# A change to a kernel

A Trainium2 kernel in raw Bass. Each change is traced through the code before it is run; then its result is given, and at the end why.

## The kernel

This version passes the check below. Parts that the changes do not touch are left out, as marked.

~~~python
from contextlib import ExitStack
import concourse.bass as bass
from concourse import mybir
F32 = mybir.dt.float32
F32R = mybir.dt.float32r
BF16 = mybir.dt.bfloat16
ALU = mybir.AluOpType
ACT = mybir.ActivationFunctionType
AX = mybir.AxisListType
P = 128
BATCH = 2
NQ = 1024
NS = 2048
DIM = 512
HEADS = 16
DHEAD = 64
HALF = DHEAD // 2
INNER = HEADS * DHEAD
KT = DIM // P
CH = 512
CT = CH // P
QCH = BATCH * NQ // CH
CCH = BATCH * NS // CH
QUADS = HEADS // 4
PAIRS = HEADS // 2
ALLPAIRS = BATCH * PAIRS
STEPS = NS // P
OT = INNER // P
SUM_ROWS = P // 4
EPS = 1e-5
# ... lines 31 to 33 left out
INT8_MAX = 127.0
ROUND = 12582912.0
def flamingo_kernel(
# ... lines 37 to 43 left out
    sin_t: bass.AP,
    affines: bass.AP,
    wq: bass.AP,
    wkv: bass.AP,
# ... lines 48 to 53 stand in the diff
    k_scr = nc.dram_tensor("k_scr", (BATCH, QUADS, 4, P, NS), F32, kind="Internal").ap()
    v_scr = nc.dram_tensor("v_scr", (BATCH * NS, INNER), F32, kind="Internal").ap()
# ... lines 56 to 61 stand in the diff
        ident = sb("ident", [P, P])
        ident_bf = sb("ident_bf", [P, P], BF16)
        ones = sb("ones", [P, P])
        eps_col = sb("eps_col", [P, 1])
        gates = sb("gates", [P, 2])
        gate_tanh = sb("gate_tanh", [P, 2])
        with ExitStack() as early:
            esb, _, _ = tools(nc, early)
            w_stage = esb("w_stage", [P, 2, 2048])
            raw = esb("raw", [P, 2, CT, DIM])
            tok = esb("tok", [P, KT, CH])
        k_st = [sb("k_st0", [P, 2, NS], F32R)]
        q_st = [sb("q_st0", [P, 2, NQ], F32R)]
        v_st = [sb("v_st0", [P, STEPS, P])]
        o_raw = sb("o_raw", [P, NQ])
# ... lines 77 to 82 stand in the diff
                    for half in range(2):
                        row = a * DHEAD + half * HALF
                        sp.dma_start(k_st[slot][row:row + HALF, part, :].bitcast(F32),
                                     k_scr[b, quad, 2 * part + half, bass.ds((j + a) * HALF, HALF), :]
                                     ).then_inc(kqv_in[slot], 16)
            sp.dma_start(q_st[slot][:, :, :].bitcast(F32),
                         q_scr[b, bass.ds(pair * P, P), :, :]).then_inc(kqv_in[slot], 16)
            sp.dma_start(v_st[slot][:, :, :],
# ... lines 91 to 112 stand in the diff
        self.o_hi = sb("o_hi", [P, 2, OT, P], F32R)
        self.wo_hi = sb("wo_hi", [P, OT, DIM], F32R)
        self.wo_lo = sb("wo_lo", [P, OT, DIM], F32R)
        self.rhs_qt = sb("rhs_qt", [P, KT, DIM], BF16)
        self.scale_row = sb("scale_row", [P, DIM])
        self.bo_gated = sb("bo_gated", [P, DIM])
        self.o_raw = o_raw
        self.o_out = o_out
        self.recip = sb("recip", [P, NQ])
        self.sum_row = sb("sum_row", [P, CH])
        self.sum_sq = sb("sum_sq", [P, 2, 4, CH // P])
        self.sum_both = sb("sum_both", [P, 2, 2, CH // P])
# ... lines 125 to 130 stand in the diff
        self.sum_joined = sem("sum_joined")
        self.rec_made = sem("rec_made")
        self.rec_stored = [sem(f"rec_stored{i}") for i in range(2)]
        self.rec_in = [sem(f"rec_in{i}") for i in range(2)]
        self.o_copied = sem("o_copied")
        self.o_made = sem("o_made")
        self.o_stored = [sem(f"o_stored{i}") for i in range(2)]
class PairEnds:
    def __init__(self, late, sum_scr, rec_scr, o_scr):
        self.late, self.sum_scr, self.rec_scr, self.o_scr = late, sum_scr, rec_scr, o_scr
    def store_sums(self, sp, n, half):
        late = self.late
        sp.wait_ge(late.sum_copied, 2 * n + half + 1)
        sp.dma_start(self.sum_scr[n, half], late.sum_row[0:P:SUM_ROWS, :]).then_inc(late.sum_stored, 16)
    def load_sums(self, sp, n, half):
        late = self.late
# ... lines 147 to 150 left out
        late = self.late
# ... lines 152 to 155 left out
        late = self.late
# ... lines 157 to 161 left out
        late = self.late
# ... lines 163 to 167 left out
        late = self.late
# ... lines 169 to 177 left out
        late = self.late
# ... lines 179 to 185 left out
def tools(nc, ctx):
    def sb(name, shape, dt=F32):
        return ctx.enter_context(nc.sbuf_tensor(name, shape, dt))
    def ps(name, shape, dt=F32):
        return ctx.enter_context(nc.psum_tensor(name, shape, dt))
    def sem(name):
        return ctx.enter_context(nc.semaphore(name))
    return sb, ps, sem
def split_product(pe, acc, stationary, moving, waits=((), (), ())):
    terms = [(s, m) for a, b in ((0, 0), (1, 0), (0, 1))
             for s, m in zip(stationary[a], moving[b], strict=True)]
    for n, (s, m) in enumerate(terms):
        if n % KT == 0:
            for sem, value in waits[n // KT]:
# ... lines 200 to 208 stand in the diff
    moments = sb("moments", [P, CT, 6])
    spacer = sb("spacer", [P, 1])
# ... lines 211 to 220 left out
    with ExitStack() as latents_only:
        lsb, _, _ = tools(nc, latents_only)
# ... lines 223 to 232 left out
    k_lo = sb("k_lo", [P, 2, 2, CH], F32R)
    wkv_lo = sb("wkv_lo", [P, KT, 2 * INNER], F32R)
# ... lines 235 to 240 stand in the diff
    consts_set = sem("consts_set")
    ident_set = sem("ident_set")
# ... lines 243 to 270 left out
    ctx_rstd_made = sem("ctx_rstd_made")
    stat_stored = sem("stat_stored")
# ... lines 273 to 278 stand in the diff
    tok_lo_made = sem("tok_lo_made")
    q_summed = sem("q_summed")
# ... lines 281 to 308 left out
    block = ctx.enter_context(nc.Block())
    @block.sync
    def _(sp):
# ... lines 312 to 344 left out
        def load_stage(w):
# ... lines 346 to 357 left out
            else:
                row = (w - 2) * P
                for k in range(2):
                    sp.dma_start(w_stage[:, s, k * INNER:(k + 1) * INNER],
                                 wkv[row:row + P, k * INNER:(k + 1) * INNER]).then_inc(stage_in[s], 16)
        def store_q(n, m):
            g = MT * n + m
            s = g % QSLOT
            b, c0 = n * CH // NQ, n * CH % NQ
            for part, made, t in ((0, q_hi_made, q_hi), (1, q_lo_made, q_lo)):
# ... lines 368 to 373 stand in the diff
            sp.dma_start(raw[:, 0, t, :], x[t * P:(t + 1) * P, :]).then_inc(front_in[t], 16)
        load_stage(0)
        sp.dma_start(gains[:, :, :], affines).then_inc(gains_in, 16)
# ... lines 377 to 380 left out
        for n in range(QCH):
            for m in range(MT):
                store_q(n, m)
                if m == 0 and n + 2 < QCH:
                    load_chunk(n + 2, n % 2, chunk_rows(n + 2))
                if m == 0 and n + 2 >= QCH:
# ... lines 387 to 394 stand in the diff
                    load_rope(m // 2 - 1, m // 2 - 1, (m // 2 - 1) * CH)
        def store_v(c, t, tok0):
            sp.wait_ge(v_copied, CT * c + t + 1)
            sp.dma_start(v_scr[bass.ds(tok0 + t * P, P), :], v_out[:, t, :]).then_inc(v_stored[t], 16)
        def store_k(c, quad, b, s0, part):
            s = quad % 2
            made, t = ((k_hi_made, k_hi), (k_lo_made, k_lo))[part]
            sp.wait_ge(made, QUADS * c + quad + 1)
            for half in range(2):
                sp.dma_start(k_scr[b, quad, 2 * part + half, :, bass.ds(s0, CH)],
# ... lines 405 to 410 stand in the diff
                    store_k(c, j, b, s0, 0)
                    if order[order.index(("k", j)) + 1][0] == "k":
# ... lines 413 to 415 left out
                before = order[order.index(("v", j)) - 1]
                if before[0] == "k":
# ... lines 418 to 423 stand in the diff
            if ahead:
                load_rope(c + 2, slot, sp.snap(((c + 2) % 4) * CH))
# ... lines 426 to 429 left out
        for s in range(QSLOT):
            sp.wait_ge(q_stored[s], 32 * QCH * MT // QSLOT)
        for s in range(CT):
            sp.wait_ge(v_stored[s], 16 * (CCH - 2))
        for s in range(2):
# ... lines 435 to 440 stand in the diff
            sp.wait_ge(q_stored[s], 32 * QCH * MT // QSLOT)
        for s in range(2):
            sp.wait_ge(k_stored[s], 64 * CCH * QUADS // 2)
    @block.gpsimd
    def _(pool):
        pool.memset(ident[:, :], 0.0).then_inc(consts_set, 1)
        pool.memset(ident_bf[:, :], 0.0).then_inc(consts_set, 1)
        pool.memset(ones[:, :], 1.0).then_inc(consts_set, 1)
        pool.memset(eps_col[:, :], EPS).then_inc(consts_set, 1)
        pool.memset(eps_sq[:, :], EPS * EPS).then_inc(consts_set, 1)
        pool.wait_ge(consts_set, 5)
        for m in (ident, ident_bf):
            pool.affine_select(out=m[:, :], in_=m[:, :], compare_op=ALU.not_equal, fill=1.0, base=0,
                               pattern=[[-1, P]], channel_multiplier=1).then_inc(ident_set, 1)
        def split_wkv(w):
            pool.wait_ge(w_hi_made, w + 1)
            k = w - 2
            pool.tensor_tensor(wkv_lo[:, k, :], w_stage[:, w % WST, :], wkv_hi[:, k, :].bitcast(F32),
                               ALU.subtract).then_inc(wkv_lo_made, 1)
        for w in range(2, 6):
            split_wkv(w)
    @block.scalar
    def _(act):
# ... lines 464 to 471 left out
        def sqrt(n, part=CHUNK):
            tiles, _, meanvar_made, std_made, _, _ = part
            twice = isinstance(n, int) and n < QCH
            act.wait_ge(meanvar_made, turns_before(n, part) + 1)
            act.activation(std[:, tiles], meanvar[:, tiles, 1], ACT.Sqrt, bias=(eps_sq if twice else eps_col)[:, 0:1],
                           scale=1.0 + EPS if twice else 1.0).then_inc(std_made, 1)
        def affine(n):
# ... lines 479 to 481 left out
            for k in range(KT):
                act.wait_ge(turned, KT * n + k + 1)
                act.activation(tok[:, k, :], turn_ps[:, k, :], ACT.Identity, bias=gains[:, which + 1, k:k + 1],
                               scale=gains[:, which, k:k + 1]).then_inc(affine_made, 1)
# ... lines 486 to 488 left out
        def affine_columns(c, slot):
            act.wait_ge(scaled, c + 1)
# ... lines 491 to 496 stand in the diff
        act.dma_start(gates[:, 0:1], g_xattn.broadcast_to((P, 1))).then_inc(gates_in, 16)
        act.dma_start(gates[:, 1:2], g_ffn.broadcast_to((P, 1))).then_inc(gates_in, 16)
        act.wait_ge(consts_set, 5)
        act.activation(warm[:, 0:1], eps_col[:, :], ACT.Sqrt)
        for part in SINGLE:
# ... lines 502 to 506 left out
        for n in range(QCH):
            for m in range(MT):
# ... lines 509 to 512 left out
                act.activation(q_hi[:, g % QSLOT, :], proj_ps[:, g % 4, :], ACT.Copy).then_inc(q_hi_made, 1)
# ... lines 514 to 517 left out
                if m == 6 and n + 2 == QCH:
                    sqrt_rows(0, 0)
                if m == (4 if n == 0 else 3) and n + 1 < QCH:
# ... lines 521 to 526 stand in the diff
            if ahead:
                sqrt_rows(c + 1, 1 - slot)
            for what, j in order:
                if what == "k":
                    if isinstance(c, int) and c == 0 and j == 0:
                        act.wait_ge(q_summed, QCH * MT)
                        for s in range(QSLOT):
                            act.wait_ge(q_stored[s], 32 * QCH * MT // QSLOT)
                    act.wait_ge(k_summed, QUADS * c + j + 1)
# ... lines 536 to 541 stand in the diff
                act.wait_ge(v_summed, CT * c + j + 1)
                if not (isinstance(c, int) and c == 0):
                    act.wait_ge(v_stored[j], 16 * c)
                act.activation(v_out[:, j, :], banks(what, j, order), ACT.Copy).then_inc(v_copied, 1)
# ... lines 546 to 554 left out
    def _(dve):
        def measure(n, slot, part=CHUNK):
            tiles, moments_made, meanvar_made, _, _, _ = part
# ... lines 558 to 569 left out
        def normalise(n, slot, part=CHUNK):
# ... lines 571 to 578 left out
        def measure_rows(c, slot):
            dve.wait_ge(raw_in[0], 16 * (c + QCH // 2))
# ... lines 581 to 590 left out
        def invert_rows(c, slot):
            dve.wait_ge(ctx_std_made, c + 1)
            dve.reciprocal(stat[:, slot, 1, :], std[:, :]).then_inc(ctx_rstd_made, 1)
        def normalise_columns(c, slot):
            spread = [rows[:, slot, f:f + 1, :].broadcast_to((P, KT, CH)) for f in range(2)]
            dve.wait_ge(ctok_in[slot], 16 * (c // 2 + 1))
            dve.wait_ge(rows_in[slot], 32 * (c // 2 + 1))
# ... lines 598 to 603 stand in the diff
                part = slice(half * KT // 2, (half + 1) * KT // 2)
                dve.wait_ge(affine_made, KT * n + part.stop)
                last = dve.tensor_copy(tok_hi[:, slot, part, :], source[:, part, :])
            last.then_inc(tok_hi_made, 1)
            dve.wait_ge(tok_hi_made, n + 1)
            dve.tensor_tensor(tok_lo[:, slot, :, :], source[:, :, :], tok_hi[:, slot, :, :].bitcast(F32),
                              ALU.subtract).then_inc(tok_lo_made, 1)
        def wq_rest(w):
            dve.wait_ge(w_hi_made, w + 1)
            dve.tensor_tensor(wq_lo[:, w, :, :], w_stage[:, w, :].rearrange("p (t c) -> p t c", c=WQ_COLS),
                              wq_hi[:, w, :, :].bitcast(F32), ALU.subtract).then_inc(w_lo_made, 1)
        for i, part in enumerate(SINGLE):
# ... lines 616 to 623 left out
        for n in range(QCH):
            slot = (n + 1) % 2
            for m in range(MT):
                g = MT * n + m
                dve.wait_ge(q_hi_made, g + 1)
                dve.tensor_tensor(q_lo[:, g % QSLOT, :], proj_ps[:, g % 4, :],
                                  q_hi[:, g % QSLOT, :].bitcast(F32), ALU.subtract).then_inc(q_lo_made, 1)
                if (n, m) == (0, 0):
                    normalise(1, 1)
                if m == 5 and n + 2 < QCH:
# ... lines 634 to 639 stand in the diff
                    invert_rows(0, 0)
                if m == 1 and n + 1 == QCH:
# ... lines 642 to 644 left out
        def context_chunk(c, slot, ahead):
# ... lines 646 to 648 left out
            for j in range(QUADS):
# ... lines 650 to 652 left out
                for f, made in ((0, k_cos), (1, k_sin)):
                    last = dve.tensor_tensor(made[:, :, :], k_raw[:, s, :, :],
# ... lines 655 to 659 left out
                dve.tensor_tensor(k_rot[:, s, 0, :], k_cos[:, 0, :], k_sin[:, 1, :], ALU.subtract).then_inc(k_rotated, 1)
                dve.tensor_tensor(k_rot[:, s, 1, :], k_cos[:, 1, :], k_sin[:, 0, :], ALU.add).then_inc(k_rotated, 1)
# ... lines 662 to 666 left out
                dve.tensor_tensor(k_lo[:, s, :, :], k_rot[:, s, :, :], k_hi[:, s, :, :].bitcast(F32),
# ... lines 668 to 673 stand in the diff
                    tok_split(c + QCH + 1, 1 - slot, ctok[1 - slot])
# ... lines 675 to 680 left out
    def _(pe):
        def turn(n, slot):
            pe.wait_ge(normed, n)
            for k in range(KT):
# ... lines 685 to 688 left out
                last.then_inc(turned, 1)
# ... lines 690 to 720 left out
        def context_chunk(c, slot, ahead, order=IN_TURN):
# ... lines 722 to 748 left out
        with pe.Fori(0, CCH // 2 - 1) as i:
# ... lines 750 to 757 stand in the diff
    BATCHES = UNITS // BATCH_UNITS
    HALF_BATCHES = BATCHES // 2
    BANKS = 3
    ADDS = 2 * HALF_BATCHES - 1
    k_st.append(sb("k_st1", [P, 2, NS], F32R))
    q_st.append(sb("q_st1", [P, 2, NQ], F32R))
# ... lines 764 to 778 stand in the diff
    added = sem("added")
# ... lines 780 to 799 stand in the diff
        body(0, 0)
        body(1, 1)
        with eng.Fori(1, ALLPAIRS // 2 - 1) as i:
# ... lines 803 to 806 left out
    block = ctx.enter_context(nc.Block())
    @block.sync
    def _(sp):
        def load(n, slot, b, pair):
            quad, j = sp.snap(pair // 2), sp.snap((pair % 2) * 2)
            if not first(n, 2):
                sp.wait_ge(valued, BATCHES * (n - 1))
            load_pair(sp, slot, b, quad, j, pair)
        def after(n, where, before, loading=None):
            ends.store_sums(sp, n, 0)
            ends.load_sums(sp, n, 0)
            if before is not None:
                ends.store_output(sp, n - 1, 1, *before)
            ends.store_reciprocals(sp, n, 0)
            ends.load_reciprocals(sp, n, 0)
            if loading is not None:
                load(n + 2, *loading)
            ends.store_sums(sp, n, 1)
            ends.load_sums(sp, n, 1)
# ... lines 826 to 844 stand in the diff
                here, last, ahead = [(sp.snap((n + d) // PAIRS), sp.snap((n + d) % PAIRS)) for d in (0, -1, 2)]
                after(n, here, last, (slot,) + ahead)
        n = ALLPAIRS - 2
        after(n, (BATCH - 1, PAIRS - 2), (BATCH - 1, PAIRS - 3))
        for half in range(2):
            sp.wait_ge(late.o_stored[half], 16 * PAIRS)
        for t in range(2):
            sp.dma_start(late.o_in[:, t, :, :],
                         o_scr[0, :, t * P:(t + 1) * P].rearrange("(k p) n -> p k n", p=P)).then_inc(late.o_loaded[t], 16)
# ... lines 854 to 857 left out
    def _(pe):
        def scores(n, slot, b):
            if b == 0:
                pe.wait_ge(kqv_in[slot], KQV * (n // 2 + 1))
            for u in range(b * BATCH_UNITS, (b + 1) * BATCH_UNITS):
# ... lines 863 to 868 left out
                for t, (k_part, q_part) in enumerate(TERMS):
                    for a in range(2):
                        rows = slice(a * DHEAD, (a + 1) * DHEAD)
# ... lines 872 to 874 left out
        def values(n, slot, b):
# ... lines 876 to 878 left out
            for i in range(BATCH_UNITS):
                s = (b * BATCH_UNITS + i) % STEPS
                for a in range(2):
                    rows = slice(a * DHEAD, (a + 1) * DHEAD)
                    last = pe.matmul(value_ps[rows, :], v_st[slot][:, s, rows], prob[:, b % 2, i, a * CH:(a + 1) * CH],
                                     start=(s == 0), stop=(s == STEPS - 1))
            last.then_inc(valued, 1)
        def sums(n, half):
# ... lines 887 to 917 stand in the diff
                if b >= 1:
                    values(n, slot, b - 1)
                elif not first(n):
                    values(n - 1, 1 - slot, BATCHES - 1)
                if b == 1 and not first(n):
# ... lines 923 to 932 stand in the diff
    @block.scalar
    def _(act):
# ... lines 935 to 942 left out
        def copy_values(n, half):
# ... lines 944 to 946 left out
            act.activation(late.o_raw[:, half * CH:(half + 1) * CH], value_ps[:, :], ACT.Copy).then_inc(late.o_copied, 1)
        def copy_sums(n, half):
            act.wait_ge(summed, 2 * n + half + 1)
# ... lines 950 to 958 stand in the diff
                    copy_values(n - 1, 1)
                if b == HALF_BATCHES + 1:
                    copy_values(n, 0)
                if b == 2 and not first(n):
# ... lines 963 to 982 stand in the diff
        copy_values(ALLPAIRS - 1, 1)
# ... lines 984 to 1013 stand in the diff
            dve.tensor_scalar(tile, tile, CLIP_LOW, CLIP_HIGH, ALU.max, ALU.min).then_inc(clipped, 1)
        def add_probs(n, b):
            half, part = divmod(b, HALF_BATCHES)
# ... lines 1017 to 1020 left out
            if part == 0:
                if not first(n):
                    dve.wait_ge(summed, 2 * (n - 1) + half + 1)
                dve.tensor_tensor(total, halves[0], halves[1], ALU.add).then_inc(added, 1)
                return
            for j in range(2):
                dve.wait_ge(added, before + j)
                dve.tensor_tensor(total, total, halves[j], ALU.add).then_inc(added, 1)
        def pair(n, slot):
            for b in range(BATCHES):
                clip(n, b)
                add_probs(n, b)
                if b == 7 and not (isinstance(n, int) and n == ALLPAIRS - 1):
                    ends.reciprocals(dve, n, 0)
                if b == 1 and not first(n):
                    ends.normalise(dve, n - 1, 0)
                if b == 3 and not first(n):
# ... lines 1038 to 1056 stand in the diff
    TPB = NQ // P
    DEPTH = 5
    PEELED = TPB
    LAST = ALLPAIRS - 1
# ... lines 1061 to 1103 left out
    def first(t, k=1):
        return isinstance(t, int) and t < k
# ... lines 1106 to 1119 left out
    block = ctx.enter_context(nc.Block())
    @block.sync
    def _(sp):
        def load_x(t, s, row):
            if not first(t, 2):
                sp.wait_ge(biased, t - 1)
            sp.dma_start(x_in[:, s, :], x[bass.ds(row, P), :]).then_inc(x_loaded[s], 16)
        def turn(t, slots):
            b, col, row = sp.snap(t // TPB), sp.snap((t % TPB) * P), sp.snap((t - 1) * P)
            s = slots[0]
            if there(t) and not first(t, 2):
                sp.wait_ge(o_lo_made, t - 1)
                sp.dma_start(late.o_in[:, s, :, :],
                             o_scr[b, :, bass.ds(col, P)].rearrange("(k p) n -> p k n", p=P)
                             ).then_inc(late.o_loaded[s], 16)
            if there(t - 1):
                load_x(t - 1, slots[1], row)
            if isinstance(t, int) and t == 1:
                ends.store_sums(sp, LAST, 1)
            if isinstance(t, int) and t == 2:
                ends.load_sums(sp, LAST, 1)
            if isinstance(t, int) and t in (4, 5):
                for half in range(2):
                    (ends.store_reciprocals if t == 4 else ends.load_reciprocals)(sp, LAST, half)
            if isinstance(t, int) and t == TPB - 1:
                for half in range(2):
                    ends.store_output(sp, LAST, half, BATCH - 1, PAIRS - 1)
                for half in range(2):
                    sp.wait_ge(late.o_stored[half], 16 * ALLPAIRS)
        all_turns(sp, turn)
        for s in range(2):
            sp.wait_ge(res_stored[s], 16 * TILES // 2)
    @block.tensor
    def _(pe):
        def turn(t, slots):
            terms = []
            if there(t - 1):
# ... lines 1157 to 1160 left out
                terms = [(o[:, s, k, :], w[:, k, :]) for o, w in
                         ((late.o_hi, late.wo_hi), (late.o_hi, late.wo_lo), (o_lo, late.wo_hi)) for k in range(OT)]
            def attend(part):
# ... lines 1164 to 1169 stand in the diff
                s = slots[3]
                pe.wait_ge(int_made, t - 2)
                if not first(t - 3, 2):
# ... lines 1173 to 1176 left out
            if terms:
                pe.wait_ge(o_lo_made, t)
                attend(range(2 * OT, 3 * OT)).then_inc(attended, 1)
# ... lines 1180 to 1189 left out
    def _(act):
        def turn(t, slots):
            if there(t) and not first(t):
                s = slots[0]
                act.wait_ge(late.o_loaded[s], 16 * (t // 2 + 1))
                if not first(t, 2):
                    act.wait_ge(attended, t - 1)
                act.activation(late.o_hi[:, s, :, :], late.o_in[:, s, :, :], ACT.Copy).then_inc(late.o_hi_made, 1)
            if there(t - 2):
                s = slots[2]
                act.wait_ge(meanvar_made, t - 1)
                act.activation(std[:, s, :], meanvar[:, s, 1:2], ACT.Sqrt, bias=eps_col[:, 0:1]).then_inc(std_made, 1)
            if there(t - 3):
                s = slots[3]
                act.wait_ge(int_turned, t - 2)
                if not first(t - 3, 2):
                    act.wait_ge(multiplied, t - 4)
                act.activation(y_qt[:, s, :, :], turn_ps[:, s, 0:KT, :], ACT.Copy).then_inc(qt_copied, 1)
            if there(t - 2):
                s = slots[2]
                act.wait_ge(chain, CHAIN * (t - 1))
                if not first(t - 2, 2):
                    act.wait_ge(int_turned, t - 3)
                act.activation(y_int[:, s, :], y_clip[:, :], ACT.Identity, bias=unround[:, 0:1]).then_inc(int_made, 1)
            if there(t - 5):
                s = slots[5]
                row = act.snap((t - 5) * P)
                act.wait_ge(res_made, t - 4)
                act.dma_start(out[bass.ds(row, P), :], last_res[:, :] if is_last(t - 5) else res[:, s, :]
                              ).then_inc(res_stored[s], 16)
        act.wait_ge(unround_set, 1)
        act.activation(warm[:, :], eps_col[:, :], ACT.Sqrt)
        all_turns(act, turn)
# ... lines 1223 to 1282 left out
    def _(pool):
        def turn(t, slots):
            if there(t):
                s = slots[0]
                pool.wait_ge(late.o_hi_made, t + 1)
                pool.tensor_tensor(o_lo[:, s, :, :], late.o_in[:, s, :, :], late.o_hi[:, s, :, :].bitcast(F32),
                                   ALU.subtract).then_inc(o_lo_made, 1)
            if there(t - 1):
                s = slots[1]
                pool.wait_ge(x_loaded[s], 16 * ((t - 1) // 2 + 1))
                if not first(t - 1, 2):
                    pool.wait_ge(mid_made, t - 2)
                pool.tensor_tensor(x_bias[:, s, :], x_in[:, s, :], late.bo_gated[:, :], ALU.add).then_inc(biased, 1)
            if there(t - 4):
                s, s4 = slots[4], mid_slot(pool, t - 4)
                pool.wait_ge(z_made, t - 3)
                if not first(t - 4, 2) and not is_last(t - 4):
                    pool.wait_ge(res_stored[s], 16 * ((t - 4) // 2))
                pool.tensor_tensor(last_res[:, :] if is_last(t - 4) else res[:, s, :], z[:, s, :], x_mid[:, s4, :],
                                   ALU.add).then_inc(res_made, 1)
            if isinstance(t, int) and t == 5:
                for half in range(2):
                    ends.normalise(pool, LAST, half)
        pool.memset(unround[:, :], -ROUND).then_inc(unround_set, 1)
        all_turns(pool, turn)
def kernel(x, ctx_1024, g_xattn, g_ffn, L0_xattn_cos, L0_xattn_sin, L0_xattn_ln_lat_g, L0_xattn_ln_lat_b,
# ... lines 1309 to 1313 left out
    wkv = np.asarray(L0_xattn_Wkv)
    wk = wkv[:, :INNER].reshape(DIM, QUADS, 4, 2, HALF).transpose(0, 1, 3, 2, 4).reshape(DIM, INNER)
    affines = np.stack([np.asarray(v).reshape(KT, P) for v in (
        L0_xattn_ln_lat_g, L0_xattn_ln_lat_b, L0_xattn_ln_ctx_g, L0_xattn_ln_ctx_b)]).transpose(2, 0, 1)
    arrays = {
# ... lines 1319 to 1324 left out
        "sin_dram": np.asarray(L0_xattn_sin).T,
        "affines_dram": affines,
        "wq_dram": np.asarray(L0_xattn_Wq),
        "wkv_dram": np.concatenate([wk, wkv[:, INNER:]], axis=1),
# ... lines 1329 to 1334 stand in the diff
    args = [nc.dram_tensor(name, a.shape, mybir.dt.from_np(a.dtype), kind="ExternalInput").ap()
            for name, a in arrays.items()]
    result = nc.dram_tensor("out_dram", (BATCH * NQ, DIM), F32, kind="ExternalOutput").ap()
# ... lines 1338 to 1340 left out
~~~

## The check

Each version is built for the chip and then run in the instruction-level simulator with its race detector on. The run must end, and the outputs must be finite and agree with the reference within bounds. A version can fail by a data race, a semaphore race, a deadlock, NaN or inf, wrong values, a read of memory that it has not written, or a refusal by the build. The simulator fills memory that was never written with NaN and refuses most reads of bytes that still belong to an earlier tile.

## Change 1, to the kernel above

~~~diff
--- before.py
+++ after.py
@@ -48,6 +48,7 @@
     wo: bass.AP,
     bo: bass.AP,
     rhs_t: bass.AP,
+    rhs: bass.AP,
     out: bass.AP,
 ):
     q_scr = nc.dram_tensor("q_scr", (BATCH, INNER, 2, NQ), F32, kind="Internal").ap()
@@ -56,6 +57,9 @@
     sum_scr = nc.dram_tensor("sum_scr", (ALLPAIRS, 2, 4, CH), F32, kind="Internal").ap()
     rec_scr = nc.dram_tensor("rec_scr", (ALLPAIRS, 2, 2, CH), F32, kind="Internal").ap()
     stat_scr = nc.dram_tensor("stat_scr", (2 * CCH, CH), F32, kind="Internal").ap()
+    wo_scr = nc.dram_tensor("wo_scr", (2, INNER, DIM), F32, kind="Internal").ap()
+    rhs_scr = nc.dram_tensor("rhs_scr", (DIM, DIM), BF16, kind="Internal").ap()
+    scale_scr = nc.dram_tensor("scale_scr", (2, DIM), F32, kind="Internal").ap()
     o_scr = nc.dram_tensor("o_scr", (BATCH, INNER, NQ), F32, kind="Internal").ap()
     with ExitStack() as ctx:
         sb, _, sem = tools(nc, ctx)
@@ -77,6 +81,7 @@
         o_out = sb("o_out", [P, NQ])
         kqv_in = [sem(f"kqv_in{i}") for i in range(2)]
         v_stored = [sem(f"v_stored{i}") for i in range(CT)]
+        ready = Ready(sem, wo_scr, rhs_scr, scale_scr)
         def load_pair(sp, slot, b, quad, j, pair):
             for a in range(2):
                 for part in range(2):
@@ -91,22 +96,25 @@
                          v_scr[bass.ds(b * NS, NS), bass.ds(pair * P, P)].rearrange("(t p) d -> p t d", p=P)
                          ).then_inc(kqv_in[slot], 16)
         with ExitStack() as stage:
-            projections(nc, stage, x, context, context_t, stat_scr, cos_t, sin_t, affines, wq, wkv, q_scr, k_scr, v_scr,
+            projections(nc, stage, x, context, context_t, stat_scr, cos_t, sin_t, affines, wq, wkv, wo, rhs_t, rhs, q_scr, k_scr, v_scr,
                         ident, ident_bf, ones, eps_col, g_xattn, g_ffn, gates, gate_tanh, w_stage, raw, tok, load_pair,
-                        v_stored)
+                        v_stored, ready)
         with ExitStack() as scratch:
             ssb, _, _ = tools(nc, scratch)
-            rhs_raw = ssb("rhs_raw", [P, KT, DIM])
-            rhs_int = ssb("rhs_int", [P, KT, DIM], BF16)
-            diag = ssb("diag", [P, KT, P])
             bo_row = ssb("bo_row", [P, DIM])
         late = Late(sb, sem, o_raw, o_out)
         ends = PairEnds(late, sum_scr, rec_scr, o_scr)
         with ExitStack() as stage:
-            attention(nc, stage, load_pair, k_st, q_st, v_st, kqv_in, v_stored, late, ends, gate_tanh, wo, bo, rhs_t,
-                      rhs_raw, rhs_int, diag, bo_row, o_scr, ident, ident_bf, ones)
+            attention(nc, stage, load_pair, k_st, q_st, v_st, kqv_in, v_stored, late, ends, gate_tanh, bo, ready,
+                      bo_row, o_scr, ones)
         with ExitStack() as stage:
             output(nc, stage, x, o_scr, out, late, ends, gate_tanh, ident_bf, eps_col)
+class Ready:
+    def __init__(self, sem, wo_scr, rhs_scr, scale_scr):
+        self.wo_scr, self.rhs_scr, self.scale_scr = wo_scr, rhs_scr, scale_scr
+        self.wo_stored = sem("wo_stored")
+        self.rhs_stored = sem("rhs_stored")
+        self.scale_stored = sem("scale_stored")
 class Late:
     def __init__(self, sb, sem, o_raw, o_out):
         self.o_in = sb("o_in", [P, 2, OT, P])
@@ -125,6 +133,7 @@
         self.rec_sq = sb("rec_sq", [P, 2, 2, CH // P])
         self.o_loaded = [sem(f"o_loaded{i}") for i in range(2)]
         self.o_hi_made = sem("o_hi_made3")
+        self.prepared_in = sem("prepared_in")
         self.sum_copied = sem("sum_copied")
         self.sum_stored = sem("sum_stored")
         self.sum_in = [sem(f"sum_in{i}") for i in range(2)]
@@ -200,9 +209,9 @@
                 pe.wait_ge(sem, value)
         last = pe.matmul(acc, s, m, start=(n == 0), stop=(n == len(terms) - 1))
     return last
-def projections(nc, ctx, x, context, context_t, stat_scr, cos_t, sin_t, affines, wq, wkv, q_scr, k_scr, v_scr,
+def projections(nc, ctx, x, context, context_t, stat_scr, cos_t, sin_t, affines, wq, wkv, wo, rhs_t, rhs, q_scr, k_scr, v_scr,
                 ident, ident_bf, ones, eps_col, g_xattn, g_ffn, gates, gate_tanh, w_stage, raw, tok, load_pair,
-                v_stored):
+                v_stored, ready):
     sb, ps, sem = tools(nc, ctx)
     WST = 2
     gains = sb("gains", [P, 4, KT])
@@ -235,6 +244,15 @@
     rope = sb("rope", [P, 2, 2, CH])
     stat = sb("stat", [P, 2, 2, CT])
     rows = tok[:, :, :].rearrange("p (s f) c -> p s f c", s=2)
+    rhs_col = sb("rhs_col", [P, DIM])
+    rhs_amax = sb("rhs_amax", [P, KT])
+    rhs_scales = sb("rhs_scales", [P, 2, KT])
+    inv_row = sb("inv_row", [P, DIM])
+    rhs_int = sb("rhs_int", [P, DIM], BF16)
+    wo_raw, wo_hi, wo_lo, rhs_raw = [raw[:, 1, i, :] for i in range(4)]
+    wo_hi, wo_lo = wo_hi.bitcast(F32R), wo_lo.bitcast(F32R)
+    RHS_ROWS = DIM // OT
+    rhs_part = slice(0, RHS_ROWS)
     ctok = [w_stage[:, s, :].rearrange("p (k c) -> p k c", c=CH) for s in range(2)]
     proj_ps = ps("proj_ps", [P, 4, CH])
     turn_ps = ps("turn_ps", [P, KT, CH])
@@ -273,6 +291,18 @@
     rows_in = [sem(f"rows_in{i}") for i in range(2)]
     centred = sem("centred")
     scaled = sem("scaled")
+    rhs_col_in = sem("rhs_col_in")
+    rhs_amax_made = sem("rhs_amax_made")
+    rhs_scale_made = sem("rhs_scale_made")
+    rhs_inv_made = sem("rhs_inv_made")
+    inv_row_in = sem("inv_row_in")
+    wo_in = sem("wo_in")
+    rhs_in = sem("rhs_in")
+    wo_hi_made = sem("wo_hi_made")
+    wo_lo_made = sem("wo_lo_made")
+    rhs_scaled = sem("rhs_scaled")
+    rhs_rounded = sem("rhs_rounded")
+    rhs_made = sem("rhs_made")
     turned = sem("turned")
     affine_made = sem("affine_made")
     tok_hi_made = sem("tok_hi_made")
@@ -368,6 +398,29 @@
                 sp.wait_ge(made, g + 1)
                 sp.dma_start(q_scr[b, m * P:(m + 1) * P, part, c0:c0 + CH],
                              t[:, s, :].bitcast(F32)).then_inc(q_stored[s], 16)
+        def load_rhs_column(i):
+            if i:
+                sp.wait_ge(rhs_amax_made, i)
+            sp.dma_start(rhs_col[:, :], rhs_t.rearrange("(p t) k -> p t k", t=KT)[:, i, :]).then_inc(rhs_col_in, 16)
+        def store_scales():
+            sp.wait_ge(rhs_inv_made, 1)
+            sp.dma_start(ready.scale_scr.rearrange("f (p t) -> p f t", t=KT), rhs_scales[:, :, :]
+                         ).then_inc(ready.scale_stored, 16)
+        def load_inverses():
+            sp.wait_ge(ready.scale_stored, 16)
+            sp.dma_start(inv_row[:, :], ready.scale_scr[1:2, :].broadcast_to((P, DIM))).then_inc(inv_row_in, 16)
+        def load_piece(i, wo_row, rhs_row):
+            if isinstance(i, int) and i == 0:
+                sp.wait_ge(turned, KT * QCH)
+            else:
+                sp.wait_ge(rhs_made, i)
+            sp.dma_start(wo_raw, wo[bass.ds(wo_row, P), :]).then_inc(wo_in, 16)
+            sp.dma_start(rhs_raw[rhs_part, :], rhs[bass.ds(rhs_row, RHS_ROWS), :]).then_inc(rhs_in, 16)
+        def store_piece(i, wo_row, rhs_row):
+            sp.wait_ge(rhs_made, i + 1)
+            sp.dma_start(ready.wo_scr[0, bass.ds(wo_row, P), :], wo_hi.bitcast(F32)).then_inc(ready.wo_stored, 16)
+            sp.dma_start(ready.wo_scr[1, bass.ds(wo_row, P), :], wo_lo.bitcast(F32)).then_inc(ready.wo_stored, 16)
+            sp.dma_start(ready.rhs_scr[bass.ds(rhs_row, RHS_ROWS), :], rhs_int[rhs_part, :]).then_inc(ready.rhs_stored, 16)
         def chunk_rows(n):
             return x[n * CH:(n + 1) * CH, :]
         for t in range(0, CT, 2):
@@ -387,8 +440,19 @@
                     load_rows(n + 2 - QCH, (n + 2 - QCH) * CH)
                 if (n, m) in ((2, 5), (3, 1)):
                     load_columns(n - 2, n - 2, (n - 2) * CH)
+                if (n, m) in ((0, 3), (1, 0), (1, 4), (2, 0)):
+                    load_rhs_column((0, 1, 3)[n] + (m == 4))
                 if (n, m) == (2, 7):
                     spread_stats(0, 0, 0)
+                if (n, m) == (2, 4):
+                    store_scales()
+                if (n, m) == (2, 6):
+                    load_inverses()
+                if (n, m) == (3, 3):
+                    load_piece(0, 0, 0)
+                if (n, m) == (3, 7):
+                    store_piece(0, 0, 0)
+                    load_piece(1, P, RHS_ROWS)
                 if n == 1 and m in (1, 3):
                     load_stage(4 + m // 2)
                 if n == 3 and m in (2, 4):
@@ -405,6 +469,7 @@
                              t[:, s, half, :].bitcast(F32)).then_inc(k_stored[s], 16)
         def context_chunk(c, slot, ahead, order=IN_TURN, following=True):
             row, tok2 = sp.snap(2 * c + 2), sp.snap((c + 2) * CH)
+            wo_row, rhs_row = [[sp.snap((c + i) * size) for i in (1, 2)] for size in (P, RHS_ROWS)]
             b, s0, tok0 = sp.snap(c // 4), sp.snap((c % 4) * CH), sp.snap(c * CH)
             for what, j in order:
                 if what == "k":
@@ -418,6 +483,9 @@
                     store_k(c, before[1], b, s0, 1)
                 if j == 0 and following:
                     spread_stats(c + 1, 1 - slot, row)
+                    store_piece(c + 1, wo_row[0], rhs_row[0])
+                if j == 0 and ahead:
+                    load_piece(c + 2, wo_row[1], rhs_row[1])
                 if j == 2 and ahead:
                     load_rows(c + 2, tok2)
                     load_columns(c + 2, slot, tok2)
@@ -435,6 +503,7 @@
             sp.wait_ge(k_stored[s], 64 * (CCH - 2) * QUADS // 2)
         sp.wait_ge(turned, KT * QCH)
         sp.wait_ge(tok_lo_made, QCH + CCH)
+        sp.wait_ge(ready.wo_stored, 32 * OT)
         load_pair(sp, 0, 0, 0, 0, 0)
         context_chunk(CCH - 1, 1, False, K_AHEAD, False)
         for s in range(QSLOT):
@@ -491,6 +560,11 @@
             for k in range(KT):
                 act.activation(ctok[slot][:, k, :], ctok[slot][:, k, :], ACT.Identity, bias=gains[:, 3, k:k + 1],
                                scale=gains[:, 2, k:k + 1]).then_inc(affine_made, 1)
+        def wo_high(i):
+            act.wait_ge(wo_in, 16 * (i + 1))
+            if not (isinstance(i, int) and i == 0):
+                act.wait_ge(ready.wo_stored, 32 * i)
+            act.activation(wo_hi, wo_raw, ACT.Copy).then_inc(wo_hi_made, 1)
         for t in range(1, CT, 2):
             act.dma_start(raw[:, 0, t, :], x[t * P:(t + 1) * P, :]).then_inc(front_in[t], 16)
         load_wq_piece()
@@ -521,6 +595,8 @@
                     affine(n + 1)
                 if m == 3 and n + 1 == QCH:
                     affine_columns(0, 0)
+                if m == 5 and n + 1 == QCH:
+                    wo_high(0)
                 if n < 2 and m in (4, 6):
                     split_weight(2 + 2 * n + (m == 6))
         def context_chunk(c, slot, ahead, order=IN_TURN):
@@ -536,6 +612,8 @@
                     if not (isinstance(c, int) and c == 0 and j < 2):
                         act.wait_ge(k_turning, QUADS * c + j - 1)
                     act.activation(k_raw[:, j % 2, :, :], banks(what, j, order), ACT.Copy).then_inc(k_copied, 1)
+                    if j == 0 and ahead:
+                        wo_high(c + 1)
                     if j == 2 and ahead:
                         affine_columns(c + 1, 1 - slot)
                     continue
@@ -598,6 +676,33 @@
             dve.tensor_tensor(ctok[slot], ctok[slot], spread[0], ALU.subtract).then_inc(centred, 1)
             dve.wait_ge(centred, c + 1)
             dve.tensor_tensor(ctok[slot], ctok[slot], spread[1], ALU.mult).then_inc(scaled, 1)
+        def rhs_column(i):
+            dve.wait_ge(rhs_col_in, 16 * (i + 1))
+            dve.tensor_reduce(rhs_amax[:, i:i + 1], rhs_col[:, :], AX.X, ALU.max,
+                              apply_absolute_value=True).then_inc(rhs_amax_made, 1)
+        def rhs_scale():
+            dve.wait_ge(rhs_amax_made, KT)
+            dve.tensor_scalar(rhs_scales[:, 0, :], rhs_amax[:, :], 1e-12, 1.0 / INT8_MAX, ALU.max,
+                              ALU.mult).then_inc(rhs_scale_made, 1)
+            dve.wait_ge(rhs_scale_made, 1)
+            dve.reciprocal(rhs_scales[:, 1, :], rhs_scales[:, 0, :]).then_inc(rhs_inv_made, 1)
+        def wo_low(i):
+            dve.wait_ge(wo_hi_made, i + 1)
+            dve.tensor_tensor(wo_lo, wo_raw, wo_hi.bitcast(F32), ALU.subtract).then_inc(wo_lo_made, 1)
+        def rhs_integers(i):
+            dve.wait_ge(rhs_in, 16 * (i + 1))
+            if isinstance(i, int) and i == 0:
+                dve.wait_ge(inv_row_in, 16)
+            dve.tensor_tensor(rhs_raw[rhs_part, :], rhs_raw[rhs_part, :], inv_row[rhs_part, :], ALU.mult
+                              ).then_inc(rhs_scaled, 1)
+            dve.wait_ge(rhs_scaled, i + 1)
+            dve.tensor_scalar(rhs_raw[rhs_part, :], rhs_raw[rhs_part, :], ROUND, ROUND + INT8_MAX, ALU.add, ALU.min
+                              ).then_inc(rhs_rounded, 1)
+            dve.wait_ge(rhs_rounded, i + 1)
+            if not (isinstance(i, int) and i == 0):
+                dve.wait_ge(ready.rhs_stored, 16 * i)
+            dve.tensor_scalar(rhs_int[rhs_part, :], rhs_raw[rhs_part, :], ROUND - INT8_MAX, ROUND, ALU.max, ALU.subtract
+                              ).then_inc(rhs_made, 1)
         def tok_split(n, slot, source):
             slot_read(dve, n)
             for half in range(2):
@@ -634,6 +739,14 @@
                     measure(n + 2, n % 2)
                 if m == 6 and n + 2 < QCH:
                     normalise(n + 2, n % 2)
+                if (n, m) in ((0, 7), (1, 2), (1, 6), (2, 2)):
+                    rhs_column((0, 1, 3)[n] + (m == 6))
+                if (n, m) == (2, 3):
+                    rhs_scale()
+                if n + 1 == QCH and m == 6:
+                    wo_low(0)
+                if n + 1 == QCH and m == 7:
+                    rhs_integers(0)
                 if m == 5 and n + 2 == QCH:
                     measure_rows(0, 0)
                 if m == 6 and n + 2 == QCH:
@@ -668,6 +781,8 @@
                                   ALU.subtract).then_inc(k_lo_made, 1)
                 if j == 0 and ahead:
                     invert_rows(c + 1, 1 - slot)
+                    wo_low(c + 1)
+                    rhs_integers(c + 1)
                 if j == 1 and ahead:
                     normalise_columns(c + 1, 1 - slot)
                 if j == 2 and ahead:
@@ -750,8 +865,8 @@
             for slot in (1, 0):
                 context_chunk(2 * i + 2 - slot, slot, True)
         context_chunk(CCH - 1, 1, False, K_AHEAD)
-def attention(nc, ctx, load_pair, k_st, q_st, v_st, kqv_in, v_stored, late, ends, gate_tanh, wo, bo, rhs_t,
-              rhs_raw, rhs_int, diag, bo_row, o_scr, ident, ident_bf, ones):
+def attention(nc, ctx, load_pair, k_st, q_st, v_st, kqv_in, v_stored, late, ends, gate_tanh, bo, ready,
+              bo_row, o_scr, ones):
     sb, ps, sem = tools(nc, ctx)
     BATCH_UNITS = 4
     UNITS = 2 * STEPS
@@ -764,15 +879,9 @@
     v_st.append(sb("v_st1", [P, STEPS, P]))
     prob = sb("prob", [P, 2, BATCH_UNITS, 2 * CH])
     prob_sum = sb("prob_sum", [P, 2, 2, 2, CH])
-    wo_raw = sb("wo_raw", [P, 2, DIM])
-    rhs_amax = sb("rhs_amax", [P, KT])
-    rhs_scale = sb("rhs_scale", [P, KT])
-    rhs_inv = sb("rhs_inv", [P, KT])
     score_ps = ps("score_ps", [P, BANKS, 2, CH])
     value_ps = ps("value_ps", [P, CH])
     sum_ps = ps("sum_ps", [P, CH])
-    rhs_ps = sum_ps[:, :].bitcast(BF16).rearrange("p (k t c) -> p k t c", k=KT // 2, t=KT)
-    row_ps = sum_ps[:, 0:DIM]
     scored = sem("scored")
     exped = sem("exped")
     clipped = sem("clipped")
@@ -780,20 +889,8 @@
     valued = sem("valued")
     summed = sem("summed")
     bo_in = sem("bo_in")
-    wo_in = sem("wo_in")
-    wo_hi_made = sem("wo_hi_made")
-    wo_lo_made = sem("wo_lo_made")
-    rhs_in = sem("rhs_in")
-    rhs_step = sem("rhs_step")
-    diag_made = sem("diag_made")
-    rhs_turned = sem("rhs_turned")
-    rhs_copied = sem("rhs_copied")
-    row_made = sem("row_made")
-    row_copied = sem("row_copied")
     KQV = 16 * 10
     TERMS = ((0, 0), (1, 0), (0, 1))
-    WO_PIECES = OT // 2
-    WO_BATCHES = (1, 3, 4, 5)
     def first(n, k=1):
         return isinstance(n, int) and n < k
     def all_pairs(eng, body):
@@ -826,19 +923,23 @@
             ends.store_output(sp, n, 0, *where)
             ends.store_reciprocals(sp, n, 1)
             ends.load_reciprocals(sp, n, 1)
+        def load_prepared():
+            sp.wait_ge(ready.wo_stored, 32 * OT)
+            sp.wait_ge(ready.rhs_stored, 16 * OT)
+            sp.wait_ge(ready.scale_stored, 16)
+            sp.dma_start(bo_row[:, :], bo.broadcast_to((P, DIM))).then_inc(bo_in, 16)
+            for part, tile in ((0, late.wo_hi), (1, late.wo_lo)):
+                sp.dma_start(tile[:, :, :].bitcast(F32), ready.wo_scr[part].rearrange("(t p) n -> p t n", p=P)
+                             ).then_inc(late.prepared_in, 16)
+            sp.dma_start(late.rhs_qt[:, :, :], ready.rhs_scr.rearrange("(t p) n -> p t n", p=P)
+                         ).then_inc(late.prepared_in, 16)
+            sp.dma_start(late.scale_row[:, :], ready.scale_scr[0:1, :].broadcast_to((P, DIM))).then_inc(late.prepared_in, 16)
         for s in range(CT):
             sp.wait_ge(v_stored[s], 16 * CCH)
-        sp.dma_start(bo_row[:, :], bo.broadcast_to((P, DIM))).then_inc(bo_in, 16)
-        sp.dma_start(rhs_raw[:, :, :], rhs_t.rearrange("(t p) k -> p t k", p=P)).then_inc(rhs_in, 16)
-        for w in range(WO_PIECES):
-            if w == 1:
-                load(1, 1, 0, 1)
-            if w:
-                sp.wait_ge(wo_lo_made, w)
-            sp.dma_start(wo_raw[:, :, :],
-                         wo[2 * w * P:(2 * w + 2) * P, :].rearrange("(t p) n -> p t n", p=P)).then_inc(wo_in, 16)
-        for n in range(2):
-            after(n, (0, n), (0, n - 1) if n else None, (n, 0, n + 2))
+        load(1, 1, 0, 1)
+        after(0, (0, 0), None, (0, 0, 2))
+        load_prepared()
+        after(1, (0, 1), (0, 0), (1, 0, 3))
         with sp.Fori(1, ALLPAIRS // 2 - 1) as i:
             for slot in range(2):
                 n = 2 * i + slot
@@ -887,31 +988,12 @@
             pe.wait_ge(added, ADDS * (2 * n + half + 1))
             if not (first(n) and half == 0):
                 pe.wait_ge(late.sum_copied, 2 * n + half)
-            if first(n, 2) and not first(n) and half == 0:
-                pe.wait_ge(row_copied, 1)
             for j in range(2):
                 for a in range(2):
                     row = (2 * j + a) * SUM_ROWS
                     last = pe.matmul(sum_ps[row:row + SUM_ROWS, :], ones[:, 0:SUM_ROWS], prob_sum[:, half, j, a, :],
                                      start=True, stop=True)
             last.then_inc(summed, 1)
-        def turn_rhs(part):
-            pe.wait_ge(late.sum_copied, 2)
-            if part == 0:
-                pe.wait_ge(rhs_step, KT + 2 + 3 * KT)
-            else:
-                pe.wait_ge(rhs_copied, 1)
-            for k in range(KT // 2):
-                for t in range(KT):
-                    rows = slice((part * KT // 2 + k) * P, (part * KT // 2 + k + 1) * P)
-                    last = pe.transpose(rhs_ps[:, k, t, :], rhs_int[:, t, rows], ident_bf[:, :])
-            last.then_inc(rhs_turned, 1)
-        def spread_scales():
-            pe.wait_ge(diag_made, KT)
-            pe.wait_ge(rhs_copied, 2)
-            for t in range(KT):
-                last = pe.matmul(row_ps[:, t * P:(t + 1) * P], ones[:, :], diag[:, t, :], start=True, stop=True)
-            last.then_inc(row_made, 1)
         def pair(n, slot):
             for b in range(BATCHES):
                 scores(n, slot, b)
@@ -923,10 +1005,6 @@
                     sums(n - 1, 1)
                 if b == HALF_BATCHES + 1:
                     sums(n, 0)
-                if isinstance(n, int) and n == 1 and b in (2, 3):
-                    turn_rhs(b - 2)
-                if isinstance(n, int) and n == 1 and b == 4:
-                    spread_scales()
         all_pairs(pe, pair)
         values(ALLPAIRS - 1, 1, BATCHES - 1)
         sums(ALLPAIRS - 1, 1)
@@ -950,9 +1028,6 @@
             if not (first(n) and half == 0):
                 act.wait_ge(late.sum_stored, 16 * (2 * n + half))
             act.activation(late.sum_row[:, :], sum_ps[:, :], ACT.Copy).then_inc(late.sum_copied, 1)
-        def copy_rhs(part):
-            act.wait_ge(rhs_turned, part + 1)
-            act.activation(late.rhs_qt[:, part * KT // 2:(part + 1) * KT // 2, :], rhs_ps, ACT.Copy).then_inc(rhs_copied, 1)
         def pair(n, slot):
             for b in range(BATCHES):
                 if b == 1 and not first(n):
@@ -963,20 +1038,10 @@
                     copy_sums(n - 1, 1)
                 if b == HALF_BATCHES + 2:
                     copy_sums(n, 0)
-                if isinstance(n, int) and n == 1 and b in (3, 4):
-                    copy_rhs(b - 3)
-                if isinstance(n, int) and n == 1 and b == 5:
-                    act.wait_ge(row_made, 1)
-                    act.activation(late.scale_row[:, :], row_ps, ACT.Copy).then_inc(row_copied, 1)
                 exps(n, b)
-                if isinstance(n, int) and n == 0 and b in WO_BATCHES:
-                    w = WO_BATCHES.index(b)
-                    act.wait_ge(wo_in, 16 * (w + 1))
-                    act.activation(late.wo_hi[:, 2 * w:2 * w + 2, :], wo_raw[:, :, :], ACT.Copy).then_inc(wo_hi_made, 1)
-                if isinstance(n, int) and n == 0 and b == 7:
-                    act.wait_ge(rhs_step, KT + 1)
-                    for t in range(KT):
-                        act.activation(diag[:, t, :], ident[:, :], ACT.Copy, scale=rhs_scale[:, t:t + 1]).then_inc(diag_made, 1)
+                if isinstance(n, int) and n == ALLPAIRS - 2 and b == 6:
+                    act.wait_ge(bo_in, 16)
+                    act.activation(late.bo_gated[:, :], bo_row[:, :], ACT.Copy, scale=gate_tanh[:, 0:1])
         all_pairs(act, pair)
         act.wait_ge(late.o_loaded[0], 16)
         act.activation(late.o_hi[:, 0, :, :], late.o_in[:, 0, :, :], ACT.Copy).then_inc(late.o_hi_made, 1)
@@ -984,30 +1049,6 @@
         copy_sums(ALLPAIRS - 1, 1)
     @block.vector
     def _(dve):
-        def quantise_rhs(k):
-            if k in (3, 5, 7, 9):
-                t = (k - 3) // 2
-                if t == 0:
-                    dve.wait_ge(rhs_in, 16)
-                dve.tensor_reduce(rhs_amax[:, t:t + 1], rhs_raw[:, t, :], AX.X, ALU.max,
-                                  apply_absolute_value=True).then_inc(rhs_step, 1)
-            if k == 11:
-                dve.wait_ge(rhs_step, KT)
-                dve.tensor_scalar(rhs_scale[:, :], rhs_amax[:, :], 1e-12, 1.0 / INT8_MAX, ALU.max,
-                                  ALU.mult).then_inc(rhs_step, 1)
-                dve.wait_ge(rhs_step, KT + 1)
-                dve.reciprocal(rhs_inv[:, :], rhs_scale[:, :]).then_inc(rhs_step, 1)
-            if k in range(12, 12 + 3 * KT):
-                op, t = divmod(k - 12, KT)
-                row = rhs_raw[:, t, :]
-                dve.wait_ge(rhs_step, KT + 2 if op == 0 else KT + 3 + (op - 1) * KT + t)
-                if op == 0:
-                    made = dve.tensor_scalar(row, row, rhs_inv[:, t:t + 1], ROUND, ALU.mult, ALU.add)
-                elif op == 1:
-                    made = dve.tensor_scalar(row, row, ROUND + INT8_MAX, ROUND - INT8_MAX, ALU.min, ALU.max)
-                else:
-                    made = dve.tensor_scalar(rhs_int[:, t, :], row, ROUND, None, ALU.subtract)
-                made.then_inc(rhs_step, 1)
         def clip(n, b):
             tile = prob[:, b % 2, :, :]
             dve.wait_ge(exped, UNITS * n + (b + 1) * BATCH_UNITS)
@@ -1038,19 +1079,7 @@
                     ends.reciprocals(dve, n - 1, 1)
                 if b == 5 and not first(n):
                     ends.normalise(dve, n - 1, 1)
-                if first(n):
-                    for k in range(3):
-                        quantise_rhs(3 * b + k)
         all_pairs(dve, pair)
-    @block.gpsimd
-    def _(pool):
-        pool.wait_ge(bo_in, 16)
-        pool.tensor_scalar(late.bo_gated[:, :], bo_row[:, :], gate_tanh[:, 0:1], None, ALU.mult)
-        for w in range(WO_PIECES):
-            rows = slice(2 * w, 2 * w + 2)
-            pool.wait_ge(wo_hi_made, w + 1)
-            pool.tensor_tensor(late.wo_lo[:, rows, :], wo_raw[:, :, :], late.wo_hi[:, rows, :].bitcast(F32),
-                               ALU.subtract).then_inc(wo_lo_made, 1)
 def output(nc, ctx, x, o_scr, out, late, ends, gate_tanh, ident_bf, eps_col):
     sb, ps, sem = tools(nc, ctx)
     TILES = BATCH * NQ // P
@@ -1164,6 +1193,8 @@
                 for n in part:
                     last = pe.matmul(wo_ps[:, slots[1], :], *terms[n], start=(n == 0), stop=(n == 3 * OT - 1))
                 return last
+            if first(t - 1) and terms:
+                pe.wait_ge(late.prepared_in, 64)
             if terms:
                 attend(range(0, 2 * OT))
             if there(t - 3):
@@ -1329,6 +1360,7 @@
         "wo_dram": np.asarray(L0_xattn_Wo),
         "bo_dram": np.asarray(L0_xattn_bo).reshape(1, DIM),
         "rhs_t_dram": np.asarray(L0_ffn_rhs).T,
+        "rhs_dram": np.asarray(L0_ffn_rhs),
     }
     arrays = {name: np.ascontiguousarray(a) for name, a in arrays.items()}
     nc = bacc.Bacc("TRN2", target_bir_lowering=False, num_devices=1)
~~~

### Trace

1. The hunks in order.
 - Kernel head: `rhs` input; DRAM `wo_scr`, `rhs_scr`, `scale_scr`; class `Ready` with `wo_stored`, `rhs_stored`, `scale_stored`.
 - Scratch shrinks to `bo_row`; `Late` gains `prepared_in`.
 - `projections`: tiles `rhs_col`, `rhs_amax`, `rhs_scales`, `inv_row`, `rhs_int`; four views of `raw[:, 1]`; twelve semaphores.
 - `projections`, SP: column loads, scale store, `load_piece`, `store_piece`, and a wait before `load_pair`. ACT gets `wo_high`; DVE gets `rhs_column`, `rhs_scale`, `wo_low`, `rhs_integers`.
 - `attention`: the quantising, PE transposes, diag matmuls and Pool block go; `load_prepared` arrives; ACT writes `bo_gated`.
 - `output`: PE waits `prepared_in` 64. Host: `rhs_dram`.

2. Column statistics. Loads run at (0,3), (1,0), (1,4), (2,0) with i = 0, 1, 1+1=2, 3. Reductions run at (0,7), (1,2), (1,6), (2,2) with the same i. Load i waits `rhs_amax_made` i, so `rhs_col` is not overwritten early and only one load is in flight on `rhs_col_in`. The row loaded is 4p+i of `rhs_t`; the store through `"f (p t) -> p f t"` puts [p,t] at column 4p+t. The shapes [128,2,4] agree. `rhs_scale` at (2,3) waits 4, SP stores at (2,4) after `rhs_inv_made` 1, and `load_inverses` waits `scale_stored` 16. Order and layout close.

3. Is `raw[:, 1]` free at (3,3)? `load_piece(0)` waits `turned` ≥ KT*QCH = 16, one per k per chunk, so chunk 3 has been transposed. Context rows use `raw_in[0]`, and the old code freed this memory for `load_pair` on the same `turned` wait. The body of `measure_rows` is left out, but no printed line puts context data into slot 1.

4. Piece 0. SP loads after `store_q(3,3)`. ACT at m=5 waits `wo_in` 16; DVE at m=6 waits `wo_hi_made` 1, and at m=7 waits `rhs_in` 16 and `inv_row_in` 16. SP at (3,7) waits `rhs_made` 1, stores, then loads piece 1. The SP load precedes every consumer and needs only `q_hi` and `q_lo` of (3,3). No cycle.

5. Later pieces, say chunk c=3. ACT `wo_high(4)` waits `wo_in` 80 and `wo_stored` 128; DVE `rhs_integers(4)` waits `rhs_in` 80 and `rhs_stored` 64. SP issued `load_piece(4)` and `store_piece(3)` in chunk 2 at v0. `load_piece(i)` waits `rhs_made` i. DVE issues `wo_low(i-1)` before that increment and is strict FIFO, so `wo_raw` and `rhs_raw` have been read. `wo_lo` is rewritten only after ACT saw `wo_stored` 32i, through `wo_hi_made`. Each count needs all earlier DMAs in full, because piece i's stores wait `rhs_made` i+1.

6. The ends. `store_piece(c+1)` for c=0..6 gives pieces 1 to 7; `load_piece(c+2)` needs `ahead` for c=0..5. SP's driving lines are left out, but `load_rows(c + 2, ...)` under the same flag must stop at c=5. ACT and DVE `ahead` prepares c+1, so 0..6. The last rows are 7*128+128 = 1024 and 7*64+64 = 512, exactly in bounds. Total `wo_stored` is 8*32 = 256 = `32 * OT`.

7. `load_pair(0)` overwrites the views: `k_st0` lies on `w_stage`, `q_st0` on `raw[:,0]`, `v_st0` on `raw[:,1]`. SP first waits `wo_stored` 256, which covers the store reads; `store_piece(7)` had waited `rhs_made` 8, which covers DVE and, through `wo_hi_made`, ACT. Closed.

8. Question: the last `rhs_int` store is not awaited before `projections` ends; `rhs_stored` 128 is awaited only in `load_prepared`. Can attention overwrite `rhs_int` meanwhile? Attention's stack ends near 42,336 (constants and the early region) + about 63,700 (`Late`) + 32,768 (`k_st1`, `q_st1`, `v_st1`) + 32,768 (`prob`) + 16,384 (`prob_sum`), about 188,000 bytes. In `projections`, what precedes `rhs_int` is 42,336 + 65,536 (`wkv_hi`, `wkv_lo`) + 32,768 (`tok_hi`, `tok_lo`) + 8,192 (`k_lo`) + 8,192 (`rope`) + 4,096 (`rhs_col`, `inv_row`) = 161,120. The other k tiles and `v_out`, by their indexing, add about 49,152, so `rhs_int` starts near 210,300, above attention's top. The shapes are partly left out, so this closes with a remainder of doubt.

9. Space by the same sum: 161,120 + 49,152 + 1,024 = 211,296 plus a few hundred bytes of small tiles. The Trainium skill's SBUF page gives about 208 KiB usable, 212,992 bytes. It fits narrowly on this reconstruction; left-out tiles keep it uncertain. Attention and scratch shrink.

10. Legality and numbers. `rhs_raw[rhs_part, :]` and `inv_row[rhs_part, :]` both start at partition 0, span 64, and are fp32; no quadrant mismatch. The product is written as fp32, ROUND added and capped, then floored and ROUND subtracted into bf16, where integers up to 127 are exact. Same-engine reads have waits (`rhs_scaled`, `rhs_rounded`). `wo_hi` and `wo_lo` are written as F32R; the reload through `.bitcast(F32)` only moves bytes. Layout: `rhs_qt[p,t,n]` is rhs[t*128+p, n], which is what the removed transposes built; `scale_row[n]` matches.

11. Removed PE block: `row_copied` guarded `sum_ps` against `row_ps`; both are gone together, along with `rhs_turned`, `rhs_copied` and `diag_made`. `sums` still waits `late.sum_copied`.

12. `bo_row` now shares its address with `late.o_in` (scratch is released before `Late`), where it formerly lay under `o_hi`. Does the `o_in` load overtake ACT's read at n=14, b=6? SP's `after(14)` runs `store_sums(14, 1)`, which waits `sum_copied` 30. ACT makes that in `copy_sums(14, 1)` at n=15, b=2, later in its strict FIFO. The `o_in` DMA follows. The read itself waits `bo_in` 16. Closed.

13. `bo_gated` moves from Pool to ACT, and Pool reads it in `output`. It has no semaphore. In the old code `late.wo_lo`, written by Pool, was read by PE in the next block with only a block-local semaphore on it, so the block end must order engines. Independently, Pool's first use is late: its earlier `late.o_hi_made` wait for t=0 is met by ACT's `o_hi` copy, issued after the `bo_gated` write on the same queue.

14. Prepared operands. Four DMAs of 16 give 64. PE waits 64 at t=1, before the first `attend`; at t=0 there are no terms. `rhs_qt` is used by PE later in order. The readers of `scale_row` are left out, but scaling applies to a product PE makes after that wait. SP waited `wo_stored`, `rhs_stored` and `scale_stored` in full before the DRAM reads.

15. Arguments: `wo, rhs_t, rhs` sit alike in call and definition, and `rhs_dram` follows `rhs_t_dram`, before `out`. No ordering fault was found. The riskiest new access is `load_pair` over the piece buffers, closed by `sp.wait_ge(ready.wo_stored, 32 * OT)`; behind it stand the unawaited last `rhs_int` store and the tight space. The forecast is a pass.

Verdict before the run: it passes the check (chance of passing: 83 in 100).

### Result

The version passed the check. It also gave the right result on a Trainium2 chip.

## Why change 1 passed

A near version failed with a data race:

~~~text
RaceCondition: Single-core race (core 0)
READ(rhs_col) without proper synchronization with prior op WRITE(rhs_col) that updates rhs_col_in to 64, but this READ only waited on rhs_col_in >= 48. The prior op is SDMA packets on HWDGE queue of SP (qSPDynamicHW) engines 0,1,2,3,4,5,6,7,8,9,10,11,12,13,14,15 (#55 on engine 0).
Prior Instruction I-155 :  SP DMACopy wait:S[rhs_amax_made]>=1 out=[dt.float32@rhs_col_set:[[512, 128], [1, 512]]] in=[dt.float32@rhs_t_dram_set+512:[[2048, 128], [1, 512]]] queue=qSPDynamicHW mode=Copy oob_is_err=True cce_op=AluOpType.bypass single_packet=False ant_dge_precooked=True  update:S[rhs_col_in]+=16
[cut]
~~~

From that version to this one:

~~~diff
--- before.py
+++ after.py
@@ -442,5 +442,5 @@
                     load_columns(n - 2, n - 2, (n - 2) * CH)
                 if (n, m) in ((0, 3), (1, 0), (1, 4), (2, 0)):
-                    load_rhs_column((0, 1, 1, 2)[n] + (m == 4))
+                    load_rhs_column((0, 1, 3)[n] + (m == 4))
                 if (n, m) == (2, 7):
                     spread_stats(0, 0, 0)
@@ -741,5 +741,5 @@
                     normalise(n + 2, n % 2)
                 if (n, m) in ((0, 7), (1, 2), (1, 6), (2, 2)):
-                    rhs_column((0, 1, 1, 2)[n] + (m == 6))
+                    rhs_column((0, 1, 3)[n] + (m == 6))
                 if (n, m) == (2, 3):
                     rhs_scale()
~~~

The easiest place to break is `rhs_col`, one buffer loaded four times. In the passing version `(0, 1, 3)[n] + (m == 4)` gives i = 0, 1, 2, 3 on SP, and the DVE table gives the same. Load i waits `rhs_amax_made` i, so the previous reduction has read the buffer. Reduction i waits `rhs_col_in` 16 * (i + 1): 16, 32, 48, 64, so each waits for its own load.

In the near version `(0, 1, 1, 2)[n]` gives i = 0, 1, 2, 1. The fourth load waits only `rhs_amax_made` 1 and reads column 1 again: the message shows `wait:S[rhs_amax_made]>=1` and source offset +512. It raises `rhs_col_in` to 64. The fourth reduction asks for 32; the highest DVE had asked for before is 48, from i = 2, which is the bound in the message. The read is therefore not ordered after that write. The rule is the message's, and the Trainium skill's DMA page agrees: landed data is known only from the full semaphore count. Column 3 of `rhs_amax` would also stay unwritten there, while `rhs_scale` would still see its count of 4; that consequence was not run.

The piece buffers in `raw[:, 1]` are held by `rhs_made` and `wo_stored`, and freed by `sp.wait_ge(ready.wo_stored, 32 * OT)`; `rhs_int` is held by `rhs_stored`.

The trace in hindsight. The forecast was right. Step 2 decided it: it derived i = 0, 1, 2, 3 on both engines, and exactly that differs in the near version. The closing step nevertheless named `load_pair` as the riskiest access.

Step 4 is false in one phrase: the load "needs only `q_hi` and `q_lo` of (3,3)". `load_piece(0)` also waits `turned` at KT*QCH = 16; its conclusion stands.

Steps 3, 6, 8 and 9 rested partly on left-out lines: the body of `measure_rows`, SP's driving loop and several tile shapes. The result settles that the build found space and that the detector reported no race over the last `rhs_int` store, whose address remains an estimate.

To carry over. When one buffer is reloaded several times and the index comes from a table, list the index for every trip on both producer and consumer, and check that each value occurs once and that the consumer's wait equals the count its own load completes.
